# A change to a kernel

A Trainium2 kernel in raw Bass. Each change is traced through the code before it is run; then its result is given, and at the end why.

## The inputs

From the reference program:

~~~python
kernel_name = 'mk_lm_tower_d1_tok_ids1024_r4_bd65de'
~~~

The reference program's inputs, by name, type and shape:

~~~text
x: int32 [32, 128]
L0_tok_emb0: float32 [5000, 256]
L0_tok_emb1: float32 [10000, 64]
L0_tok_emb2: float32 [10000, 16]
L0_tok_emb3: float32 [7000, 4]
L0_tok_proj0: float32 [256, 256]
L0_tok_proj1: float32 [256, 64]
L0_tok_proj2: float32 [256, 16]
L0_tok_proj3: float32 [256, 4]
L0_attn_w1_w: float32 [256, 256]
L0_attn_w1_b: float32 [256]
L0_attn_v1_w: float32 [256, 256]
L0_attn_v1_b: float32 [256]
L0_attn_w2_w: float32 [256, 256]
L0_attn_w2_b: float32 [256]
L0_attn_conv_w: float32 [256, 1, 3]
L0_attn_A: float32 [256, 16]
L0_attn_B_ssm: float32 [256, 16]
L0_attn_C_ssm: float32 [256, 16]
L0_attn_D_ssm: float32 [256]
L0_ffn_t_emb: float32 [4, 256]
L0_ffn_sw1: float32 [256, 512]
L0_ffn_sb1: float32 [512]
L0_ffn_sw3: float32 [256, 512]
L0_ffn_sb3: float32 [512]
L0_ffn_sw2: float32 [512, 256]
L0_ffn_sb2: float32 [256]
L0_ffn_w1: float32 [8, 256, 256]
L0_ffn_b1: float32 [8, 256]
L0_ffn_w2: float32 [8, 256, 256]
L0_ffn_b2: float32 [8, 256]
~~~

## The kernel

This version passes the check below. Parts that the changes do not touch are left out, as marked.

~~~python
from contextlib import ExitStack
import concourse.bass as bass
from concourse import mybir
F32 = mybir.dt.float32
F32R = mybir.dt.float32r
F16 = mybir.dt.float16
I32 = mybir.dt.int32
ALU = mybir.AluOpType
ACT = mybir.ActivationFunctionType
AX_X = mybir.AxisListType.X
P = 128
BATCH, SEQ, D = 32, 128, 256
VOCAB = 32000
CAT = 384
KC = CAT // P
HALVES = D // P
RES = 8
GROUPS = BATCH * SEQ // (P * RES)
GTOK = P * RES
BLK = 512
STATES = 16
HS = 512
HR = 256
UNITS = 8
EMB_SCALE = float(D) ** 0.5
EPS = 1e-5
CH = 16
NQ = D // CH
TRIGHT, TLEFT = 4, 6
TRING = TRIGHT + TLEFT
YLEN = 256
PAIRS = CH // 2
HALF = SEQ // 2
C_W1B, C_V1B, C_CONV = 0, 2, 4
C_A, C_B, C_C, C_D = 10, 42, 74, 106
C_SB1, C_SB3, C_B1 = 108, 112, 116
NSMALL = 132
OLD, SHARED, NEW = range(3)
PLAN = [(OLD, 0, 0), (OLD, 1, 1), (SHARED, 0, 2), (SHARED, 1, 0), (SHARED, 2, 2), (SHARED, 3, 0), (NEW, 0, 2), (NEW, 1, 3)]
LEAD = 5
X1, V = range(2)
PROJ = [(X1, 0), (X1, 1), (V, 0), (X1, 2), (V, 1), (X1, 3), (V, 2), (V, 3)]
X1_AT = [PROJ.index((X1, g)) for g in range(4)]
def slot_of(r):
    return 3 * r % RES
def tower(nc, ids, table, small, rows, w_a, w_b, w_e, kernel_rows, h_rows, out):
    ctx = ExitStack()
    with ctx:
        _tower(nc, ctx, ids, table, small, rows, w_a, w_b, w_e, kernel_rows, h_rows, out)
def _tower(nc, ctx, ids, table, small, rows, w_a, w_b, w_e, kernel_rows, h_rows, out):
    def sem(name):
        return ctx.enter_context(nc.semaphore(name))
    def sb(stack, name, shape, dt, side):
        return stack.enter_context(nc.sbuf_tensor(name, shape, dt, side=side))
    R, L = "right", "left"
    v_sb = sb(ctx, "v_sb", [P, HALVES, BATCH * SEQ], F32, R)
    w2_hi = sb(ctx, "w2_hi", [P, HALVES, D], F32R, R)
    w2_lo = sb(ctx, "w2_lo", [P, HALVES, D], F32R, R)
# ... lines 59 to 62 left out
    ident = sb(ctx, "ident", [P, P], F32, R)
# ... lines 64 to 108 left out
    h_in = sb(ctx, "h_in", [P, 2, GROUPS, D], F32, L)
# ... lines 110 to 117 left out
    ssm_mem.close()
    h2_sb = sb(ctx, "h2_sb", [P, 2, GROUPS, D], F32, R)
    h2n = sb(ctx, "h2n", [P, 4, D], F32, R)
    h2nT_hi = sb(ctx, "h2nT_hi", [P, 2, HALVES, BLK], F32R, R)
    h2nT_lo = sb(ctx, "h2nT_lo", [P, 2, HALVES, BLK], F32R, R)
    hid_hi = sb(ctx, "hid_hi", [P, 4, BLK], F32R, R)
    hid_lo = sb(ctx, "hid_lo", [P, 4, BLK], F32R, R)
# ... lines 125 to 127 left out
    ps = [ctx.enter_context(nc.psum_tensor(f"ps{i}", [P, BLK], F32)) for i in range(8)]
    CATP, EMBP, HNP, XP, MM = ps[0:2], ps[2:4], ps[4], ps[5], ps[6:8]
# ... lines 130 to 186 left out
    h_back = [sem(f"h_back{s}") for s in range(2)]
    h_biased = sem("h_biased")
    zc_hi_done = sem("zc_hi_done")
    zc_lo_done = sem("zc_lo_done")
    w2_done = sem("w2_done")
    h2_done = sem("h2_done")
    stats2_done = sem("stats2_done")
    aggr2_done = sem("aggr2_done")
    eps2_done = sem("eps2_done")
    rstd2_done = sem("rstd2_done")
    h2n_done = sem("h2n_done")
    h2_biased = sem("h2_biased")
    tr2_done = sem("tr2_done")
    h2nT_hi_done = sem("h2nT_hi_done")
    h2nT_lo_done = sem("h2nT_lo_done")
    up_done = sem("up_done")
    act_done = sem("act_done")
# ... lines 204 to 210 left out
    def f32(ap):
        return ap.bitcast(F32)
    def need(eng, signal, count, passed=None, value=1):
        if isinstance(count, int):
            if count > 0:
                eng.wait_ge(signal, count)
            return
        if passed is not None:
            eng.compute_val(count)
            eng.wait_ge(passed, value)
        eng.wait_ge(signal, count)
    def phase_a(i):
        def there(back):
            return 0 <= i - back < GROUPS if isinstance(i, int) else True
        out_ = []
        def add(name, back, index):
            if there(back):
                out_.append((name, i - back if back else i, index))
        def behind(name, r, lag, positions=range(RES)):
            at = (r - 3 - lag) % RES
            if at in positions:
                add(name, 1 if r >= 3 + lag else 2, positions.index(at))
        for r in range(RES):
# ... lines 234 to 251 left out
            add("mm", 2, 5 + r) if r < 3 else add("mm", 1, r - 3)
        return out_
    def need_hn(eng, i, r):
        if isinstance(i, int) and i <= 0:
            if i == 0:
                eng.wait_ge(hn_first, r + 1)
        else:
            need(eng, hn_done, RES * (i - 1) + r + 1)
    def run_phase_a(eng, tasks):
        def body(i):
            for name, group, index in phase_a(i):
                if name in tasks:
                    tasks[name](group, index)
        body(0)
        body(1)
        with eng.Fori(2, GROUPS) as i:
            body(i)
        body(GROUPS)
        body(GROUPS + 1)
    K_FIRST = 1 + 2 * 5 + 1
    BIAS_STEPS = 1 + 2 * RES
    def hn_bank():
        return HNP[:, :].rearrange("c (r h p) -> c h p r", r=2, h=HALVES)
    def hnT_at(t, i, pair):
        v = t[:, bass.ds(i & 1, 1), :, :].rearrange("c o h (p r) -> c (o h) p r", r=RES)
        return v[:, :, :, 2 * pair:2 * pair + 2]
    def x_bank():
        return XP[:, :].rearrange("u (b c) -> u c b", b=4)
    def x_at(t, i, u):
        k, half = u // 2, u % 2
        return t[:, half * P:(half + 1) * P, bass.ds(8 * i + 4 * k, 4)]
    def toep(q):
        slot = q % TRING
        return toep_r[:, slot, :, :, :, :] if slot < TRIGHT else toep_l[:, slot - TRIGHT, :, :, :, :]
    def y_part(q, bank, w):
        v = ps[2 * (q % 2) + bank][:, :].rearrange("t (c w b) -> t b w c", w=2, b=BATCH)
        return v[:, :, w, :]
    def y_at(q, bank):
        first = q * CH + bank * CH // 2
        return y_sb[:, :, first:first + CH // 2]
    def yt_bank(u):
        return ps[4 * (1 - u // 8) + u % 4]
    def tr2_bank(e, g):
        bank = ps[5 if isinstance(e, int) and e == 0 and g % 2 else 7]
        return bank[:, 0:D].rearrange("c (h p) -> c h p", h=HALVES)
    def w2_bank(e, g):
        return ps[(4, 5, 6, 4)[g] if isinstance(e, int) and e == 0 else 6]
    def z_cols(e, g):
        r = (3 * e) & (RES - 1)
        v = v_sb[:, :, g * GTOK:(g + 1) * GTOK].rearrange("c h (p r) -> c h r p", r=RES)
        return v[:, :, bass.ds(r, 1), :].rearrange("c h o p -> c h (o p)")
    free = o_sb[:, :, :, :].rearrange("p a g c -> p (a g c)")
    raws = [raw_w2, stage[:, 2:4, :], stage[:, 1, :]] + [free[:, n * BLK:(n + 1) * BLK] for n in range(4)]
    raws += [stage[:, 0, :], stage[:, 2:4, :]]
    his = [w2_hi[:, :, :].rearrange("p k n -> p (k n)"), ex1_hi[:, :, :]] + [sw_hi[:, n, :] for n in range(6)]
    los = [w2_lo[:, :, :].rearrange("p k n -> p (k n)"), ex1_lo[:, :, :]] + [sw_lo[:, n, :] for n in range(6)]
    his, los = his + [ex0_hi[:, :, :]], los + [ex0_lo[:, :, :]]
    sources = [w_b[:, 0, :], w_e[RES - 1]] + [w_b[:, n, :] for n in range(1, 7)] + [w_e[0]]
    LO_BY = (1, 1, 0, 0, 0, 0, 0, 0, 1)
    PIECES = [(raws[n], his[n], los[n], piece_sem[n], 16, LO_BY[n], LO_BY[:n + 1].count(LO_BY[n]), sources[n])
              for n in range(9)]
    block = ctx.enter_context(nc.Block())
    @block.sync
    def _(sp):
        sp.dma_start(x_ids[:, :, :], ids.rearrange("(g p r) -> p g r", p=P, r=RES)).then_inc(ids_in, 16)
        sp.dma_start(vec[:, :], small).then_inc(vec_in, 16)
        sp.dma_start(raw_a[:, 0:KC * D], w_a[:, 0:KC * D]).then_inc(wa_in, 16)
        def h_store(i, r):
            need(sp, h_done, RES * i + r + 1, ids_in, 16)
            sp.dma_start(h_rows[slot_of(r), :, bass.ds(i, 1), :].rearrange("p o c -> p (o c)"),
                         h_ring[:, r % 4, :]).then_inc(h_stored[r % 4], 16)
        def h_load(e, par):
            sp.dma_start(h_in[:, par, :, :],
                         h_rows[bass.ds(e, 1), :, :, :].rearrange("o p g c -> (o p) g c")).then_inc(h_back[par], 16)
        def toep_part(q, h, t):
            src = bass.AP(kernel_rows.tensor, q * PAIRS * 2 * YLEN + 2 * (h * HALF + t),
                          [[2, HALF], [2 * YLEN, PAIRS], [1, 2 * (SEQ - t)]])
            dst = toep(q)[h::2, :, t:, :, :].rearrange("p j t c w -> p j (t c w)").bitcast(F32)
            sp.dma_start(dst, src).then_inc(toep_in[q % TRING], 16)
        def toep_load(q):
            toep_part(q, 0, HALF if q >= TRING else 0)
            toep_part(q, 1, 0)
        def piece_in(n):
            raw, _, _, signal, _, _, _, src = PIECES[n]
            sp.dma_start(raw, src).then_inc(signal, 16)
        for r in range(RES):
            h_store(0, r)
            if r == 0:
                sp.dma_start(raw_a[:, KC * D:], w_a[:, KC * D:]).then_inc(wa_in, 16)
                piece_in(0)
        sp.dma_start(bias_row[:, 0:1, :], bass.AP(rows.tensor, D, [[0, P], [D, 1], [1, D]])).then_inc(rows_in, 16)
        sp.dma_start(bias_e[:, :, :], bass.AP(rows.tensor, 2 * D, [[0, P], [D, RES], [1, D]])).then_inc(rows_in, 16)
        with sp.Fori(1, GROUPS - 1) as i:
            for r in range(RES):
# ... lines 346 to 365 left out
        def store(e, par):
            need(sp, o_done, GROUPS * e + GROUPS, ids_in, 16)
            r = (3 * e) & (RES - 1)
            dst = out.rearrange("(g p r) c -> r p g c", p=P, r=RES)
            sp.dma_start(dst[bass.ds(r, 1), :, :, :].rearrange("o p g c -> (o p) g c"),
                         o_sb[:, par, :, :]).then_inc(stored[par], 16)
        def piece_used(n):
            sp.wait_ge(w_lo_done[PIECES[n][5]], PIECES[n][6])
        sp.wait_ge(ssm_done, 2 * (TRING - 3))
        h_load(0, 0)
        sp.wait_ge(bias_step, BIAS_STEPS)
        sp.dma_start(w2_bias, bass.AP(rows.tensor, 0, [[0, P], [D, 1], [1, D]])).then_inc(rows_in, 16)
        piece_in(1)
        h_load(1, 1)
# ... lines 380 to 384 left out
        piece_in(8)
        sp.wait_ge(h2_done, GROUPS)
        h_load(2, 0)
        store(0, 0)
# ... lines 389 to 403 left out
    def _(pool):
        nc.gpsimd.memset(ident[:, :], 0.0).then_inc(ident_step, 1)
        nc.gpsimd.memset(zero[:, :], 0.0)
        nc.gpsimd.memset(minus_half[:, :], -0.5).then_inc(half_set, 1)
        nc.gpsimd.memset(x_pad[:, :, :, :], 0.0).then_inc(pad_zero, 1)
        nc.gpsimd.memset(k_row[:, :, :, :].rearrange("p n c w -> p (n c w)").bitcast(F32), 0.0).then_inc(row_zero, 1)
        def gather(i, r):
            n = RES * i + r
            if i:
                pool.wait_ge(cat_tr, n - RES + 1)
            else:
                pool.wait_ge(cat_zero, r + 1)
            if n == 0:
                pool.wait_ge(ids_in, 16)
            pool.indirect_dma_start(cat[:, r, :], None, table,
                                    bass.IndirectOffsetOnAxis(ap=x_ids[:, i, r:r + 1], axis=0),
                                    bounds_check=VOCAB - 1, oob_is_err=False).then_inc(gathered[r], 16)
        def power_pair(n, m):
            pool.wait_ge(eps_done, n // 2 + 1)
            nc.gpsimd.tensor_tensor(rstd[:, m:m + 2], rstd[:, m:m + 2], minus_half[:, :].broadcast_to([P, 2]),
                                    ALU.pow).then_inc(rstd_done, 2)
        def power_step(n, m, s_eps, s_rstd):
            need(pool, s_eps, n + 1, half_set)
            nc.gpsimd.tensor_tensor(rstd[:, m:m + 1], rstd[:, m:m + 1], minus_half[:, :], ALU.pow).then_inc(s_rstd, 1)
        k_steps = 0
        def k_link(ins):
            nonlocal k_steps
            k_steps += 1
            ins.then_inc(k_pool, 1)
        def double(k, first, n_states):
            n = 1 << k
            at = slice(first, first + n_states)
            by = abar[:, k, at].rearrange("p (s o) -> p s o", o=1).broadcast_to([P, n_states, n])
            k_link(nc.gpsimd.tensor_tensor(power[:, at, n:2 * n], power[:, at, 0:n], by, ALU.mult))
        def fold(half, first, width, keep):
            at = half * STATES + first
            k_link(nc.gpsimd.tensor_tensor(power[:, at:at + width, :], power[:, at:at + width, :],
                                           power[:, at + keep:at + keep + width, :], ALU.add))
        def kernel_step(n):
            halves = power[:, :, :].rearrange("p (h s) t -> p h s t", h=HALVES)
            row_hi, row_lo = [k_row[:, SEQ - 1:2 * SEQ - 1, :, w].rearrange("p t c -> p c t") for w in range(2)]
            if n == 0:
# ... lines 446 to 470 left out
        def piece_lo(n):
            src, hi, lo, _, _, _, _, _ = PIECES[n]
            pool.wait_ge(w_hi_done, n + 1)
            nc.gpsimd.tensor_tensor(lo, src, f32(hi), ALU.subtract).then_inc(w_lo_done[1], 1)
        def group(i):
            for r in range(RES):
                if i == GROUPS - 1 and r == 0:
                    piece_lo(0)
                if r % 2 == 0 and (r or i):
                    power_pair(RES * i + r - 2, (r - 2) % 4)
                if r + LEAD < RES:
# ... lines 482 to 504 left out
        def link(ins):
            nonlocal steps
            steps += 1
            ins.then_inc(bias_step, 1)
            pool.wait_ge(bias_step, steps)
# ... lines 510 to 516 left out
        def expert_in(n, par):
            x = (n + (RES - 1)) & (RES - 1)
            pool.dma_start(stage[:, 2 * par:2 * par + 2, :],
                           w_e[bass.ds(x, 1), :, :, :].rearrange("o p k n -> (o p) k n")).then_inc(ex_in[par], 16)
        def expert_split(n, par, times):
            to = 1 - par
            need(pool, ex_in[par], 16 * times - 16, half_set)
            nc.gpsimd.tensor_copy(ex_hi[to][:, :, :], stage[:, 2 * par:2 * par + 2, :]).then_inc(ex_hi_done, 1)
            need(pool, ex_hi_done, n - 1, half_set)
            nc.gpsimd.tensor_tensor(ex_lo[to][:, :, :], stage[:, 2 * par:2 * par + 2, :], f32(ex_hi[to][:, :, :]),
                                    ALU.subtract).then_inc(ex_done, 1)
            need(pool, ex_done, n - 1, half_set)
        def mixer_lo(e, g):
            need(pool, zc_hi_done, GROUPS * e + g + 1, half_set)
            nc.gpsimd.tensor_tensor(zc_lo[:, g, :, :], z_cols(e, g), f32(zc_hi[:, g, :, :]),
                                    ALU.subtract).then_inc(zc_lo_done, 1)
        def mixer_bias(e, par, g):
            need(pool, h2n_done, GROUPS * e + g + 1, half_set)
            at = h2_sb[:, par, g, :]
            nc.gpsimd.tensor_tensor(at, at, bias_e[:, bass.ds(e, 1), :].rearrange("p o c -> p (o c)"),
                                    ALU.add).then_inc(h2_biased, 1)
        def mixer_1():
# ... lines 539 to 542 left out
            for g in range(GROUPS):
                power_step(GROUPS + g, g, eps2_done, rstd2_done)
                if g < 2:
                    mixer_bias(0, 0, g + 2)
# ... lines 547 to 550 left out
        def mixer(e, par, times):
            mixer_lo(e, 0)
            mixer_lo(e, 1)
            for g in range(GROUPS):
                power_step(GROUPS * e + g, g, eps2_done, rstd2_done)
                if g == GROUPS - 1 and times is not None:
                    add_w2_bias(1 - par, times)
                mixer_bias(e, par, g)
                if g + 2 < GROUPS:
                    mixer_lo(e, g + 2)
        def add_w2_bias(par, times):
            need(pool, h_back[par], 16 * times, half_set)
            at = h_in[:, par, :, :]
            nc.gpsimd.tensor_tensor(at, at, w2_bias[:, :, :].broadcast_to([P, GROUPS, D]), ALU.add).then_inc(h_biased, 1)
        def slot(e, par, times, load=True, bias=True):
            if isinstance(e, int) and e == 0:
                mixer_1()
            else:
                mixer(e + 1, 1 - par, times if bias else None)
            if load:
                expert_in(e + 3, 1 - par)
            need(pool, l2_done, UNITS * e + 2, half_set)
            expert_split(e + 2, par, times)
# ... lines 574 to 579 left out
        for g in range(GROUPS):
            power_step(g, g, eps2_done, rstd2_done)
        pool.wait_ge(w_lo_done[0], LO_BY.count(0))
        expert_in(2, 0)
# ... lines 584 to 587 left out
        slot(5, 1, 4)
        slot(6, 0, 5, load=False, bias=False)
    @block.scalar
    def _(act):
        act.wait_ge(vec_in, 16)
        nc.scalar.activation(abar[:, 0, :], vec[:, C_A:C_A + 32], ACT.Sigmoid).then_inc(abar_done, 1)
        act.wait_ge(half_set, 1)
        nc.scalar.activation(warm_out[:, 0:1], zero[:, :], ACT.Silu)
        act.wait_ge(wa_in, 16)
        nc.scalar.copy(proj_hi[:, :, :].rearrange("p k n -> p (k n)"), raw_a[:, 0:KC * D]).then_inc(wa_hi, 1)
        def piece_hi(n):
            src, hi, _, signal, count, _, _, _ = PIECES[n]
            act.wait_ge(signal, count)
            nc.scalar.copy(hi, src).then_inc(w_hi_done, 1)
        def cat_hi(i, r):
            n = RES * i + r
            need(act, cat_tr, n + 1)
            nc.scalar.copy(catT_hi[:, r % 2, :, :].rearrange("p k n -> p (k n)"), CATP[r % 2][:, 0:CAT]).then_inc(catT_hi_done, 1)
        def h_out(i, r):
            n = RES * i + r
            need(act, emb_done, n + 1)
            uses = 2 * i + r // 4
            need(act, h_stored[r % 4], 16 * uses)
            need_hn(act, i - 1 if r < 4 else i, (r - 4) % RES)
            if isinstance(i, int) and n == 0:
                act.wait_ge(mask_step, 2)
            in_vocab = mask[:, bass.ds(i, 1), r:r + 1].rearrange("p o r -> p (o r)")
            nc.scalar.activation(h_ring[:, r % 4, :], EMBP[r % 2][:, 0:D], ACT.Identity, scale=in_vocab).then_inc(h_done, 1)
        def norm(i, r):
            if not isinstance(i, int) or i:
                return
            act.wait_ge(shift_done, r + 1)
            need(act, hn_turned, r // 2 - 1)
            nc.scalar.activation(hn[:, r % 4, :], h_ring[:, r % 4, :], ACT.Identity, bias=shift[:, r % 4:r % 4 + 1],
                                 scale=rstd[:, r % 4:r % 4 + 1]).then_inc(hn_first, 1)
            if r == 7:
                piece_hi(0)
            if r == 5:
                act.wait_ge(wa_in, 32)
                nc.scalar.copy(wv_hi[:, :, :, :].rearrange("p a k n -> p (a k n)"), raw_a[:, KC * D:]).then_inc(wa_hi, 1)
        def hn_hi(i, pair):
            need(act, hn_turned, 4 * i + pair + 1)
            nc.scalar.copy(hnT_at(hnT_hi, i, pair), hn_bank()).then_inc(hnT_hi_done, 1)
        def x_hi_part(i, u):
            need(act, x_turned, 4 * i + u + 1)
            nc.scalar.copy(x_at(x_hi, i, u), x_bank()).then_inc(x_hi_done, 1)
        def out_(i, at):
            kind, g = PROJ[at]
            need(act, mm_done, 8 * i + at + 1)
            k, half = g // 2, g % 2
            if kind == X1:
                need(act, sil_done, 4 * i + g - 1)
                src = MM[at % 2][:, :].rearrange("p (b t) -> p b t", t=SEQ)
                nc.scalar.activation(x_mid[:, g % 2, :, :], src, ACT.Identity, bias=mid_bias[:, half:half + 1],
# ... lines 642 to 648 left out
        def silu(i, g):
            need(act, conv_done, 4 * i + g + 1)
            by_half = x_sil[:, g, :, :].rearrange("c b (k h) -> c b h k", h=2)
            mid = x_mid[:, g % 2, :, :].rearrange("c b (h k) -> c b h k", h=2)
            nc.scalar.activation(by_half[:, :, ::-1, ::-1], mid, ACT.Silu).then_inc(sil_done, 1)
        act.wait_ge(pad_zero, 1)
        run_phase_a(act, {"cat": cat_hi, "emb": h_out, "norm": norm, "hn": hn_hi, "x": x_hi_part, "out": out_, "silu": silu})
        for q in range(NQ):
            if q == 1:
                act.wait_ge(rows_in, 32)
                nc.scalar.mul(bias_row[:, 0, :], bias_row[:, 0, :], 0.5).then_inc(bias_scaled, 1)
                nc.scalar.mul(bias_e[:, :, :].rearrange("p e c -> p (e c)"), bias_e[:, :, :].rearrange("p e c -> p (e c)"),
                              0.25).then_inc(bias_scaled, 1)
            for bank in range(2):
                act.wait_ge(ssm_done, 2 * q + bank + 1)
                nc.scalar.copy(y_at(q, bank), y_part(q, bank, 1)).then_inc(y_low, 1)
        act.wait_ge(ssm_done, 2 * NQ)
        piece_hi(1)
        def zc(e, g):
            n = GROUPS * e + g
            if isinstance(e, int) and e == 0:
                act.wait_ge(z_done, 8 + 2 * g + 2)
            need(act, w2_done, n - 3)
            nc.scalar.copy(zc_hi[:, g, :, :], z_cols(e, g)).then_inc(zc_hi_done, 1)
        def turn2_hi(e, par, g):
            need(act, tr2_done, GROUPS * e + g + 1)
            nc.scalar.copy(h2nT_hi[:, par, :, g * P:(g + 1) * P], tr2_bank(e, g)).then_inc(h2nT_hi_done, 1)
        def activate(e, n):
            kind, j, bank = PLAN[n]
            need(act, up_done, UNITS * e + n + 1)
            if kind == SHARED:
                nc.scalar.activation(act_out[:, n % 4, :], ps[bank][:, :], ACT.Silu,
                                     bias=vec[:, C_SB1 + j:C_SB1 + j + 1]).then_inc(act_done, 1)
            else:
                x = (e + (RES - 1)) & (RES - 1) if kind == OLD else e
                nc.scalar.activation(act_out[:, n % 4, :], ps[bank][:, :], ACT.Gelu,
                                     bias=vec[:, bass.ds(C_B1 + 2 * x + j, 1)]).then_inc(act_done, 1)
        def hidden_hi(e, n):
            kind, j, bank = PLAN[n]
            if kind == SHARED:
                need(act, gated, 4 * e + j + 1)
            else:
                need(act, act_done, UNITS * e + n + 1)
            nc.scalar.mul(hid_hi[:, n % 4, :], act_out[:, n % 4, :], 0.5 if kind == SHARED else 0.25).then_inc(hid_hi_done, 1)
        def slot(e, par, ahead, before):
            for n in range(UNITS):
                if ahead and 1 <= n <= 4:
                    zc(e + 1, n - 1)
                if n == 6:
                    nc.scalar.activation(warm_out[:, 1:2], zero[:, :], ACT.Gelu)
                activate(e, n)
                if n or before:
                    hidden_hi(*((e, n - 1) if n else (e - 1, UNITS - 1)))
                if ahead and 3 <= n <= 6:
                    turn2_hi(e + 1, 1 - par, n - 3)
        for g in range(GROUPS):
            zc(0, g)
        nc.scalar.activation(warm_out[:, 1:2], zero[:, :], ACT.Gelu)
        piece_hi(2)
        piece_hi(3)
        for g in range(GROUPS):
            turn2_hi(0, 0, g)
            piece_hi(4 + g)
        piece_hi(8)
        slot(0, 0, True, False)
        with act.Fori(0, 3) as i:
            slot(2 * i + 1, 1, True, True)
            slot(2 * i + 2, 0, True, True)
        slot(RES - 1, 1, False, True)
        hidden_hi(RES - 1, UNITS - 1)
    @block.vector
    def _(dve):
        for r in range(RES):
            nc.vector.memset(cat[:, r, :], 0.0).then_inc(cat_zero, 1)
        steps = 0
        def link(ins):
            nonlocal steps
            steps += 1
            ins.then_inc(k_step, 1)
            dve.wait_ge(k_step, steps)
        dve.wait_ge(ids_in, 16)
        all_ids = x_ids[:, :, :].rearrange("p g r -> p (g r)")
        all_mask = mask[:, :, :].rearrange("p g r -> p (g r)")
        nc.vector.tensor_scalar(all_mask, all_ids, float(VOCAB), EMB_SCALE, ALU.is_lt, ALU.mult).then_inc(mask_step, 1)
        dve.wait_ge(mask_step, 1)
        nc.vector.scalar_tensor_tensor(all_mask, all_ids, 0.0, all_mask, ALU.is_ge, ALU.mult).then_inc(mask_step, 1)
        dve.wait_ge(vec_in, 16)
        for half in range(HALVES):
            nc.vector.tensor_tensor(mid_bias[:, half:half + 1], vec[:, C_W1B + half:C_W1B + half + 1],
                                    vec[:, C_CONV + 3 * half + 1:C_CONV + 3 * half + 2], ALU.mult)
        link(nc.vector.tensor_tensor(power[:, :, 0], vec[:, C_B:C_B + 32], vec[:, C_C:C_C + 32], ALU.mult))
        dve.wait_ge(abar_done, 1)
        def square(k):
            link(nc.vector.tensor_tensor(abar[:, k + 1, :], abar[:, k, :], abar[:, k, :], ALU.mult))
        def double(k):
            n = 1 << k
            by = abar[:, k, :].rearrange("p (s o) -> p s o", o=1).broadcast_to([P, HALVES * STATES, n])
            link(nc.vector.tensor_tensor(power[:, :, n:2 * n], power[:, :, 0:n], by, ALU.mult))
            square(k)
        def last_square():
            square(5)
            assert steps == K_FIRST
        double(0)
        double(1)
        dve.wait_ge(wa_hi, 1)
# ... lines 754 to 756 left out
        def cat_lo(i, r):
            need(dve, catT_hi_done, RES * i + r + 1)
            nc.vector.tensor_tensor(catT_lo[:, r % 2, :, :].rearrange("p k n -> p (k n)"), CATP[r % 2][:, 0:CAT],
                                    f32(catT_hi[:, r % 2, :, :].rearrange("p k n -> p (k n)")),
                                    ALU.subtract).then_inc(catT_lo_done, 1)
            if isinstance(i, int) and RES * i + r in beside_cat:
                beside_cat[r]()
        def bn_stats(src, m, s_stats):
            nc.vector.bn_stats(stat[:, m, :], src).then_inc(s_stats, 1)
        def bn_aggr(n, m, s_stats, s_aggr):
            need(dve, s_stats, n + 1, pad_zero)
            nc.vector.bn_aggr(mv[:, m, :], stat[:, m, :]).then_inc(s_aggr, 1)
        def add_eps(n, m, s_aggr, s_eps):
            need(dve, s_aggr, n + 1)
            nc.vector.tensor_scalar(rstd[:, m:m + 1], mv[:, m, 1:2], EPS, None, ALU.add).then_inc(s_eps, 1)
        def normalize(n, src, dst, m, s_rstd, s_out):
            need(dve, s_rstd, n + 1)
            nc.vector.tensor_scalar(dst, src, mv[:, m, 0:1], rstd[:, m:m + 1], ALU.subtract, ALU.mult).then_inc(s_out, 1)
        def stats(i, r):
            n = RES * i + r
            need(dve, h_done, n + 1, pad_zero)
            bn_stats(h_ring[:, r % 4, :], r % 4, stats_done)
        def aggr(i, r):
            bn_aggr(RES * i + r, r % 4, stats_done, aggr_done)
        def eps(i, r):
            m = r % 4
            need(dve, aggr_done, RES * i + r + 2)
            nc.vector.tensor_scalar(rstd[:, m:m + 2], mv[:, m:m + 2, 1], EPS, None, ALU.add).then_inc(eps_done, 1)
        def norm(i, r):
            n = RES * i + r
            m = r % 4
            if isinstance(i, int) and i == 0:
                dve.wait_ge(rstd_done, n + 1)
                nc.vector.scalar_tensor_tensor(shift[:, m:m + 1], mv[:, m, 0:1], -1.0, rstd[:, m:m + 1], ALU.mult,
                                               ALU.mult).then_inc(shift_done, 1)
            else:
                normalize(n, h_ring[:, m, :], hn[:, m, :], m, rstd_done, hn_done)
        def hn_lo(i, pair):
            need(dve, hnT_hi_done, 4 * i + pair + 1)
            nc.vector.tensor_tensor(hnT_at(hnT_lo, i, pair), hn_bank(), f32(hnT_at(hnT_hi, i, pair)),
                                    ALU.subtract).then_inc(hnT_lo_done, 1)
        def x_lo_part(i, u):
            need(dve, x_hi_done, 4 * i + u + 1)
            nc.vector.tensor_tensor(x_at(x_lo, i, u), x_bank(), x_at(x_hi, i, u), ALU.subtract).then_inc(x_lo_done, 1)
        def conv_before(i, g):
            c = C_CONV + 3 * (g % 2)
            need(dve, mm_evac, 8 * i + X1_AT[g] + 1)
            nc.vector.scalar_tensor_tensor(x_mid[:, g % 2, :, :], x_pad[:, g % 2, :, 0:SEQ], vec[:, c:c + 1],
                                           x_mid[:, g % 2, :, :], ALU.mult, ALU.add).then_inc(conv_left, 1)
        def conv_after(i, g):
            c = C_CONV + 3 * (g % 2)
            need(dve, conv_left, 4 * i + g + 1)
            nc.vector.scalar_tensor_tensor(x_mid[:, g % 2, :, :], x_pad[:, g % 2, :, 2:SEQ + 2], vec[:, c + 2:c + 3],
                                           x_mid[:, g % 2, :, :], ALU.mult, ALU.add).then_inc(conv_done, 1)
        run_phase_a(dve, {"cat": cat_lo, "stats": stats, "norm": norm, "aggr": aggr, "conv_left": conv_before, "eps": eps,
                            "conv_right": conv_after, "hn": hn_lo, "x": x_lo_part})
        def piece_lo(n):
            src, hi, lo, _, _, _, _, _ = PIECES[n]
            dve.wait_ge(w_hi_done, n + 1)
            nc.vector.tensor_tensor(lo, src, f32(hi), ALU.subtract).then_inc(w_lo_done[0], 1)
        def z_part(u):
            half, k = u // 8, u % 8
            dve.wait_ge(yt_filled, u + 1)
            at = v_sb[:, half, k * BLK:(k + 1) * BLK]
            nc.vector.tensor_tensor(at, yt_bank(u)[:, :], at, ALU.mult).then_inc(z_done, 1)
        for q in range(NQ):
            for bank in range(2):
                dve.wait_ge(y_low, 2 * q + bank + 1)
                nc.vector.tensor_tensor(y_at(q, bank), y_part(q, bank, 0), y_at(q, bank), ALU.add).then_inc(y_done, 1)
            if q > NQ // 2:
                z_part(q - NQ // 2 - 1)
        z_part(NQ // 2 - 1)
        def mixer_out(e, par, g):
            n = GROUPS * e + g
            need(dve, w2_done, n + 1)
            need(dve, h_biased, e + 1)
            if g == 0:
                need(dve, o_done, GROUPS * (e - 1))
            at = h2_sb[:, par, g, :]
            nc.vector.tensor_tensor(at, w2_bank(e, g)[:, 0:D], h_in[:, par, g, :], ALU.add).then_inc(h2_done, 1)
            need(dve, h2_done, n + 1, pad_zero)
            bn_stats(at, g, stats2_done)
        def mixer_stats(e, g):
            n = GROUPS * e + g
            bn_aggr(n, g, stats2_done, aggr2_done)
            add_eps(n, g, aggr2_done, eps2_done)
        def mixer_norm(e, par, g):
            normalize(GROUPS * e + g, h2_sb[:, par, g, :], h2n[:, g, :], g, rstd2_done, h2n_done)
        def turn2_lo(e, par, g):
            need(dve, h2nT_hi_done, GROUPS * e + g + 1)
            nc.vector.tensor_tensor(h2nT_lo[:, par, :, g * P:(g + 1) * P], tr2_bank(e, g),
                                    f32(h2nT_hi[:, par, :, g * P:(g + 1) * P]), ALU.subtract).then_inc(h2nT_lo_done, 1)
        def gate(e, n):
            kind, j, bank = PLAN[n]
            if kind == SHARED:
                need(dve, act_done, UNITS * e + n + 1)
                nc.vector.scalar_tensor_tensor(act_out[:, n % 4, :], ps[bank + 1][:, :], vec[:, C_SB3 + j:C_SB3 + j + 1],
                                               act_out[:, n % 4, :], ALU.add, ALU.mult).then_inc(gated, 1)
        def hidden_lo(e, n):
            kind, j, bank = PLAN[n]
            need(dve, hid_hi_done, UNITS * e + n + 1)
            nc.vector.scalar_tensor_tensor(hid_lo[:, n % 4, :], act_out[:, n % 4, :], 0.5 if kind == SHARED else 0.25,
                                           f32(hid_hi[:, n % 4, :]), ALU.mult, ALU.subtract).then_inc(hid_lo_done, 1)
        def finish(e, par, times):
            last_slot = isinstance(e, int) and e == RES - 1
            if last_slot:
                dve.wait_ge(l2_half_done, 1)
            else:
                need(dve, l2_done, UNITS * e + UNITS)
            need(dve, h2_biased, GROUPS * e + GROUPS)
            need(dve, stored[par], times)
            for g in range(GROUPS):
                if last_slot and g == 2:
                    dve.wait_ge(l2_done, UNITS * RES)
                nc.vector.tensor_tensor(o_sb[:, par, g, :], ps[4 + g // 2][:, (g % 2) * D:(g % 2 + 1) * D],
                                        h2_sb[:, par, g, :], ALU.add).then_inc(o_done, 1)
        def slot(e, par, ahead, before, times=0):
            for n in range(UNITS):
                if n == 2 and before:
                    finish(e - 1, 1 - par, times)
                if ahead and 2 <= n <= 5:
                    mixer_out(e + 1, 1 - par, n - 2)
                    mixer_stats(e + 1, n - 2)
                gate(e, n)
                if n or before:
                    hidden_lo(*((e, n - 1) if n else (e - 1, UNITS - 1)))
                if ahead and 2 <= n <= 5:
                    mixer_norm(e + 1, 1 - par, n - 2)
                if ahead and 3 <= n <= 6:
                    turn2_lo(e + 1, 1 - par, n - 3)
        for u in range(8, 16):
            z_part(u)
        for g in range(GROUPS):
            mixer_out(0, 0, g)
            if g >= 1:
                mixer_norm(0, 0, g - 1)
            mixer_stats(0, g)
            if g >= 2:
                turn2_lo(0, 0, g - 2)
        piece_lo(2)
        mixer_norm(0, 0, 3)
        turn2_lo(0, 0, 2)
        piece_lo(3)
        turn2_lo(0, 0, 3)
        piece_lo(4)
        piece_lo(5)
        piece_lo(6)
        piece_lo(7)
        slot(0, 0, True, False)
        slot(1, 1, True, True)
        slot(2, 0, True, True)
        with dve.Fori(0, 2) as i:
            slot(2 * i + 3, 1, True, True, 16 * i + 16)
            slot(2 * i + 4, 0, True, True, 16 * i + 16)
        slot(RES - 1, 1, False, True, 16 * 3)
        hidden_lo(RES - 1, UNITS - 1)
        finish(RES - 1, 1, 16 * 3)
    @block.tensor
    def _(pe):
        def three(out_, hi, lo, rhs_hi, rhs_lo, start, stop, shared_bank=False):
            kw = {"skip_group_check": True} if shared_bank else {}
            nc.tensor.matmul(out_, hi, rhs_hi, start=start, stop=False, **kw)
            nc.tensor.matmul(out_, hi, rhs_lo, start=False, stop=False, **kw)
            return nc.tensor.matmul(out_, lo, rhs_hi, start=False, stop=stop, **kw)
        def cat_turn(i, r):
            need(pe, gathered[r], 16 * (i + 1))
            need(pe, catT_lo_done, RES * i + r - 1)
            for k in range(KC):
                last = nc.tensor.transpose(CATP[r % 2][:, k * P:(k + 1) * P], cat[:, r, k * P:(k + 1) * P], ident[:, :])
            last.then_inc(cat_tr, 1)
        def embed(i, r):
            n = RES * i + r
            need(pe, catT_lo_done, n + 1)
            need(pe, h_done, n - 1)
            if isinstance(i, int) and n == 0:
                pe.wait_ge(wa_lo, 1)
            for k in range(KC):
                last = three(EMBP[r % 2][:, 0:D], catT_hi[:, r % 2, k, :], catT_lo[:, r % 2, k, :],
                             proj_hi[:, k, :], proj_lo[:, k, :], k == 0, k == KC - 1)
            last.then_inc(emb_done, 1)
        def hn_turn(i, pair):
            need_hn(pe, i, 2 * pair + 1)
            need(pe, hnT_lo_done, 4 * i + pair)
            for r in range(2):
                for half in range(HALVES):
                    at = (r * HALVES + half) * P
                    last = nc.tensor.transpose(HNP[:, at:at + P], hn[:, (2 * pair + r) % 4, half * P:(half + 1) * P],
                                               ident[:, :])
            last.then_inc(hn_turned, 1)
        def x_turn(i, u, last_one=False):
            if isinstance(i, int) and i == GROUPS - 1 and u == 3 and not last_one:
                return
            need(pe, sil_done, 4 * i + u + 1)
            need(pe, x_lo_done, 4 * i + u)
            for b in range(4):
                last = nc.tensor.transpose(XP[:, b * P:(b + 1) * P], x_sil[:, u, b, :], ident[:, :])
            last.then_inc(x_turned, 1)
        def project(i, at):
# ... lines 955 to 957 left out
            need(pe, mm_evac, 8 * i + at - 1)
            if isinstance(i, int) and i == 0 and at == 0:
                pe.wait_ge(wv_lo_done, 2)
            for kk in range(HALVES):
                x_parts = [t[:, bass.ds(i & 1, 1), kk, k * BLK:(k + 1) * BLK].rearrange("p o n -> p (o n)")
                           for t in (hnT_hi, hnT_lo)]
                last = three(MM[at % 2][:, :], wv_hi[:, which, kk, half * P:(half + 1) * P],
                             wv_lo[:, which, kk, half * P:(half + 1) * P], *x_parts, kk == 0, kk == HALVES - 1)
            last.then_inc(mm_done, 1)
        pe.wait_ge(ident_step, 2)
        run_phase_a(pe, {"cat": cat_turn, "emb": embed, "hn": hn_turn, "x": x_turn, "mm": project})
        def y_turn(u):
            half, k = u // 8, u % 8
            if k >= 4:
                pe.wait_ge(z_done, u - 3)
            for b in range(4):
                last = nc.tensor.transpose(yt_bank(u)[:, b * P:(b + 1) * P],
                                           y_sb[:, 4 * k + b, half * P:(half + 1) * P], ident[:, :])
            last.then_inc(yt_filled, 1)
        pe.wait_ge(x_lo_done, 15)
        pe.wait_ge(h_done, RES * GROUPS)
        for q in range(NQ):
            loads = q // TRING
            pe.wait_ge(toep_in[q % TRING], 32 * (1 + loads))
            for j in range(CH):
                c = q * CH + j
                bank, k = j // (CH // 2), j % (CH // 2)
                if k == 0 and q >= 2:
                    pe.wait_ge(y_done, 2 * (q - 2) + bank + 1)
                at = ps[2 * (q % 2) + bank][:, k * 2 * BATCH:(k + 1) * 2 * BATCH]
                t_hi, t_lo = toep(q)[:, j // 2, :, j % 2, 0], toep(q)[:, j // 2, :, j % 2, 1]
                nc.tensor.matmul(at, t_hi, x_sb[:, c, :, :].rearrange("u w b -> u (w b)"), start=True, stop=False,
                                 skip_group_check=True)
                last = nc.tensor.matmul(at[:, 0:BATCH], t_lo, x_hi[:, c, :], start=False, stop=True,
                                        skip_group_check=True)
                if k == CH // 2 - 1:
                    last.then_inc(ssm_done, 1)
            if q == 0:
                x_turn(GROUPS - 1, 3, last_one=True)
            if q == NQ // 2 - 1:
                pe.wait_ge(x_lo_done, 16)
            if q >= NQ // 2:
                if q == NQ // 2:
                    pe.wait_ge(y_done, NQ)
                y_turn(q - NQ // 2)
        def mixer_mm(e, g):
            n = GROUPS * e + g
            need(pe, zc_lo_done, n + 1)
            if isinstance(e, int) and e == 0:
                need(pe, h2_done, g - 2)
            else:
                need(pe, h2_done, n)
            for k in range(HALVES):
                last = three(w2_bank(e, g)[:, 0:D], zc_hi[:, g, k, :], zc_lo[:, g, k, :],
                             w2_hi[:, k, :], w2_lo[:, k, :], k == 0, k == HALVES - 1)
            last.then_inc(w2_done, 1)
        def mixer_turn(e, g):
            n = GROUPS * e + g
            need(pe, h2n_done, n + 1)
            if isinstance(e, int) and e == 0:
                need(pe, h2nT_lo_done, g - 1)
                need(pe, h2_done, 2)
            else:
                need(pe, h2nT_lo_done, n)
            for half in range(HALVES):
                last = nc.tensor.transpose(tr2_bank(e, g)[:, half, :], h2n[:, g, half * P:(half + 1) * P],
                                           ident[:, :])
            last.then_inc(tr2_done, 1)
        def free_banks(e, n):
            acts, gates = {0: (0, None), 1: (None, 0), 2: (0, None), 3: (2, None), 4: (3, 1), 5: (4, 2), 6: (5, None),
                           7: (None, 3)}[n]
            if acts is not None:
                need(pe, act_done, UNITS * e + acts)
            if gates is not None:
                need(pe, gated, 4 * e + gates)
        def hidden(e, par, n):
            kind, j, bank = PLAN[n]
            free_banks(e, n)
            if kind == NEW and j == 0:
                need(pe, ex_done, e)
            for which in range(2 if kind == SHARED else 1):
                for k in range(HALVES):
                    if kind == SHARED:
                        w_hi = sw_hi[:, 2 * which + k, j * P:(j + 1) * P]
                        w_lo = sw_lo[:, 2 * which + k, j * P:(j + 1) * P]
                    else:
                        m = par if kind == NEW else 1 - par
                        at = slice(k * HR + j * P, k * HR + (j + 1) * P)
                        w_hi, w_lo = ex_hi[m][:, 0, at], ex_lo[m][:, 0, at]
                    last = three(ps[bank + which][:, :], w_hi, w_lo, h2nT_hi[:, par, k, :], h2nT_lo[:, par, k, :],
                                 k == 0, k == HALVES - 1)
            last.then_inc(up_done, 1)
        def second(e, par, n):
            kind, j, bank = PLAN[n]
            need(pe, hid_lo_done, UNITS * e + n + 1)
            if n == 0:
                need(pe, o_done, GROUPS * e)
            if n == 2 and isinstance(e, int) and e == 0:
                pe.wait_ge(w_lo_done[0], LO_BY.count(0))
            if kind == SHARED:
                at = slice(j % 2 * D, (j % 2 + 1) * D)
                w_hi, w_lo = sw_hi[:, 4 + j // 2, at], sw_lo[:, 4 + j // 2, at]
            else:
                m = par if kind == NEW else 1 - par
                w_hi, w_lo = ex_hi[m][:, 1, j * D:(j + 1) * D], ex_lo[m][:, 1, j * D:(j + 1) * D]
            for g in range(GROUPS):
                last = three(ps[4 + g // 2][:, (g % 2) * D:(g % 2 + 1) * D], hid_hi[:, n % 4, g * P:(g + 1) * P],
                             hid_lo[:, n % 4, g * P:(g + 1) * P], w_hi, w_lo, n == 0 and g % 2 == 0, n == UNITS - 1,
                             shared_bank=True)
                if isinstance(e, int) and e == RES - 1 and n == UNITS - 1 and g == 1:
                    last.then_inc(l2_half_done, 1)
            last.then_inc(l2_done, 1)
        def slot(e, par, ahead, before):
            need(pe, h2nT_lo_done, GROUPS * e + GROUPS)
            first_use = {0: (1,), 2: (5,), 6: (8,)} if isinstance(e, int) and e == 0 else {}
            for n in range(UNITS):
                for piece in first_use.get(n, ()):
                    pe.wait_ge(w_lo_done[PIECES[piece][5]], PIECES[piece][6])
                hidden(e, par, n)
                if ahead and 3 <= n <= 6:
                    mixer_turn(e + 1, n - 3)
                if n >= 2:
                    second(e, par, n - 2)
                elif before:
                    second(e - 1, 1 - par, UNITS - 2 + n)
                if ahead and 1 <= n <= 4:
                    mixer_mm(e + 1, n - 1)
# ... lines 1085 to 1090 left out
        for g in range(GROUPS):
            mixer_turn(0, g)
        slot(0, 0, True, False)
        with pe.Fori(0, 3) as i:
            slot(2 * i + 1, 1, True, True)
            slot(2 * i + 2, 0, True, True)
        slot(RES - 1, 1, False, True)
        second(RES - 1, 1, UNITS - 2)
        second(RES - 1, 1, UNITS - 1)
def kernel(**inputs):
# ... lines 1101 to 1105 left out
    def tiles(w):
        k, n = w.shape
        return np.ascontiguousarray(w.reshape(k // P, P, n).transpose(1, 0, 2).reshape(P, -1))
    def cols(v):
        v = v.reshape(-1, P, v.size // v.shape[0] if v.ndim > 1 else 1)
        return v.transpose(1, 0, 2).reshape(P, -1)
    def pairs(v):
        return v.reshape(P, -1)
    table = np.zeros((VOCAB, CAT), np.float32)
    proj = np.zeros((CAT, D), np.float32)
# ... lines 1116 to 1131 left out
    arrays = {k: np.ascontiguousarray(v) for k, v in arrays.items()}
    nc = bacc.Bacc("TRN2", target_bir_lowering=False, num_devices=1)
    args = [nc.dram_tensor(f"{k}_dram", v.shape, mb.dt.from_np(v.dtype), kind="ExternalInput").ap()
            for k, v in arrays.items()]
    scratch = nc.dram_tensor("kernel_rows_dram", (P, 2 * YLEN), F32, kind="Internal").ap()
    h_rows = nc.dram_tensor("h_rows_dram", (RES, P, GROUPS, D), F32, kind="Internal").ap()
    out = nc.dram_tensor("out_dram", (BATCH * SEQ, D), F32, kind="ExternalOutput").ap()
    tower(nc, *args, scratch, h_rows, out)
    r = run(nc, [{f"{k}_dram": v for k, v in arrays.items()}], core_ids=[0])
    return r.results[0]["out_dram"].reshape(BATCH, SEQ, D)
~~~

## The check

Each version is built for the chip and then run in the instruction-level simulator with its race detector on. The run must end, and the outputs must be finite and agree with the reference within bounds. A version can fail by a data race, a semaphore race, a deadlock, NaN or inf, wrong values, a read of memory that it has not written, or a refusal by the build. The simulator fills memory that was never written with NaN and refuses most reads of bytes that still belong to an earlier tile. The race detector takes semaphore waits and drains, with what follows from them, as order. Queue order serves between TensorE's matmuls and transposes, except in the row-tile case below; on another engine it does not order a compute instruction's write after an earlier compute instruction's read, whatever the distance. It also counts as data races, when nothing orders them, two engines on one PSUM bank and 32-partition quadrant, reads included; two matmuls from different row tiles of one tiling mode into one bank and quadrant; and two Pool instructions in which different Q7 cores both read or both write the same 16 partitions, the cores being counted from each operand's start partition. A wait on an engine's compute instruction covers its earlier compute instructions. Most reads of SBUF or PSUM bytes last written under another tensor's name are refused, padding included.

## Change 1, to the kernel above

~~~diff
--- before.py
+++ after.py
@@ -292,10 +292,11 @@
     def yt_bank(u):
         return ps[4 * (1 - u // 8) + u % 4]
     def tr2_bank(e, g):
-        bank = ps[5 if isinstance(e, int) and e == 0 and g % 2 else 7]
-        return bank[:, 0:D].rearrange("c (h p) -> c h p", h=HALVES)
+        first = isinstance(e, int) and e == 0
+        bank = ps[g if first else 7][:, 0:D]
+        return bank.rearrange("c (h p) -> c h p", h=HALVES)
     def w2_bank(e, g):
-        return ps[(4, 5, 6, 4)[g] if isinstance(e, int) and e == 0 else 6]
+        return ps[4 + g if isinstance(e, int) and e == 0 else 6]
     def z_cols(e, g):
         r = (3 * e) & (RES - 1)
         v = v_sb[:, :, g * GTOK:(g + 1) * GTOK].rearrange("c h (p r) -> c h r p", r=RES)
@@ -701,6 +702,9 @@
                     hidden_hi(*((e, n - 1) if n else (e - 1, UNITS - 1)))
                 if ahead and 3 <= n <= 6:
                     turn2_hi(e + 1, 1 - par, n - 3)
+        def h2_first(g):
+            act.wait_ge(h2n_done, g + 1)
+            nc.scalar.copy(h2_sb[:, 0, g, :], w2_bank(0, g)[:, 0:D]).then_inc(h2_done, 1)
         for g in range(GROUPS):
             zc(0, g)
         nc.scalar.activation(warm_out[:, 1:2], zero[:, :], ACT.Gelu)
@@ -708,6 +712,7 @@
         piece_hi(3)
         for g in range(GROUPS):
             turn2_hi(0, 0, g)
+            h2_first(g)
             piece_hi(4 + g)
         piece_hi(8)
         slot(0, 0, True, False)
@@ -886,15 +891,20 @@
                     turn2_lo(e + 1, 1 - par, n - 3)
         for u in range(8, 16):
             z_part(u)
+        def stats_first(g):
+            dve.wait_ge(w2_done, g + 1)
+            bn_stats(w2_bank(0, g)[:, 0:D], g, stats2_done)
+        def norm_first(g):
+            normalize(g, w2_bank(0, g)[:, 0:D], h2n[:, g, :], g, rstd2_done, h2n_done)
         for g in range(GROUPS):
-            mixer_out(0, 0, g)
+            stats_first(g)
             if g >= 1:
-                mixer_norm(0, 0, g - 1)
+                norm_first(g - 1)
             mixer_stats(0, g)
             if g >= 2:
                 turn2_lo(0, 0, g - 2)
         piece_lo(2)
-        mixer_norm(0, 0, 3)
+        norm_first(3)
         turn2_lo(0, 0, 2)
         piece_lo(3)
         turn2_lo(0, 0, 3)
@@ -1002,22 +1012,22 @@
                 y_turn(q - NQ // 2)
         def mixer_mm(e, g):
             n = GROUPS * e + g
-            need(pe, zc_lo_done, n + 1)
-            if isinstance(e, int) and e == 0:
-                need(pe, h2_done, g - 2)
+            first = isinstance(e, int) and e == 0
+            if first:
+                pe.wait_ge(h_biased, 1)
+                nc.tensor.matmul(w2_bank(0, g)[:, 0:D], ident[:, :], h_in[:, 0, g, :], start=True, stop=False)
+                pe.wait_ge(zc_lo_done, g + 1)
             else:
+                need(pe, zc_lo_done, n + 1)
                 need(pe, h2_done, n)
             for k in range(HALVES):
                 last = three(w2_bank(e, g)[:, 0:D], zc_hi[:, g, k, :], zc_lo[:, g, k, :],
-                             w2_hi[:, k, :], w2_lo[:, k, :], k == 0, k == HALVES - 1)
+                             w2_hi[:, k, :], w2_lo[:, k, :], k == 0 and not first, k == HALVES - 1)
             last.then_inc(w2_done, 1)
         def mixer_turn(e, g):
             n = GROUPS * e + g
             need(pe, h2n_done, n + 1)
-            if isinstance(e, int) and e == 0:
-                need(pe, h2nT_lo_done, g - 1)
-                need(pe, h2_done, 2)
-            else:
+            if not isinstance(e, int) or e:
                 need(pe, h2nT_lo_done, n)
             for half in range(HALVES):
                 last = nc.tensor.transpose(tr2_bank(e, g)[:, half, :], h2n[:, g, half * P:(half + 1) * P],
~~~

### Trace

1. The hunks in order.
   - `tr2_bank(0, g)` becomes ps[g], banks 0 to 3 (was 7, 5, 7, 5). `w2_bank(0, g)` becomes ps[4+g], banks 4 to 7 (was 4, 5, 6, 4). Other experts keep 7 and 6.
   - ScalarE gains `h2_first(g)`: wait `h2n_done` g+1, copy ps[4+g] to `h2_sb[:, 0, g, :]`, increment `h2_done`. It runs between `turn2_hi(0, 0, g)` and `piece_hi(4 + g)`.
   - VectorE loses `mixer_out(0, 0, g)`. `stats_first` and `norm_first` read ps[4+g] directly.
   - TensorE: `mixer_mm(0, g)` waits `h_biased` 1, multiplies `ident` by `h_in[:, 0, g, :]` with start=True, then waits `zc_lo_done` g+1 and accumulates. The `h2_done` wait goes.
   - `mixer_turn(0, g)` loses its waits on `h2nT_lo_done` and `h2_done`.

2. Value and legality. `ident` and `h_in` are both F32 in SBUF, and the output is [128, 256] fp32, 1 KiB of one bank. The product is ident.T @ h_in = h_in. The start flag clears the bank's bits. For k=0 the expression `k == 0 and not first` is False, so six matmuls add, and the last has stop=True. The Trainium skill's PSUM page says a matmul without the flag adds where the bit is set, and the identity matmul has set it on all 256 columns. The sum is z@w2 + h_in with bias, which is what `mixer_out` formed.

3. Does the identity matmul overwrite ps[4+g] while z products are still read there? It now precedes the `zc_lo_done` wait. `yt_bank(u)` is ps[4+u%4] for u=0 to 7, read by `z_part(0..7)`. TensorE's `y_turn(15)` has k=7 and waits `z_done` 12; `z_part` runs in u order on VectorE, so the eight readers are finished. The calls of `y_turn(8..15)` and `mixer_mm(0, g)` are in left-out lines 1085 to 1090. `zc(0, 3)` needs `z_done` 16, and therefore every turn, before `mixer_mm(0, 3)` can finish; the turns thus come ahead of at least that last one. The usual order, turns first, closes this.

4. Is `h_in[:, 0]` ready, and when is it reloaded? `h_biased` 1 is raised by Pool's `add_w2_bias`, the increment the old VectorE code waited for. The reload `h_load(2, 0)` follows sync's wait for `h2_done` 4. That is raised by `h2_first(3)`, after `h2n_done` 4, after `stats_first(3)`, after `w2_done` 4, which covers the identity matmuls. Ordered.

5. Banks 0 to 3 for the transposes. `mixer_turn(0, 0)` waits `h2n_done` 1. `norm_first(0)` comes after `z_part(8..15)` on VectorE, and a wait covers earlier instructions, so the last readers of ps[0..3] are done. Each g has its own bank, so the removed waits guarded nothing that remains. ScalarE reads with `turn2_hi`, and VectorE's `turn2_lo` waits `h2nT_hi_done` g+1, so the two reads do not meet. The first `hidden` write to ps[0] follows the slot's wait for `h2nT_lo_done` 4, after all those reads.

6. Banks 4 to 7: do VectorE and ScalarE collide? `bn_stats` and `normalize` of g both precede `h2n_done` g+1, and `h2_first(g)` waits for that. VectorE's next reads are in other banks. Each instruction takes one PSUM tensor; `mv` and `rstd` are SBUF scalars.
   Later writers: `mixer_mm(1, 0)` writes ps[6] after `need(pe, h2_done, 4)`, which covers all four ScalarE copies. It is issued in `slot` at n=1. `second(0, 0, 0)` to ps[4..5] at n=2 and `mixer_turn(1, 0)` to ps[7] at n=3 follow on TensorE.

7. `h2_done` has two incrementing engines: can VectorE's increment meet a wait meant for ScalarE's? VectorE's first is `mixer_out(1, 1, 0)`, which needs `w2_done` 5. `mixer_mm(1, 0)` raises that only after `h2_done` 4. So 1 to 4 are ScalarE's alone and 5 onward VectorE's. Sync's wait for 4 and VectorE's own wait for 5 are unambiguous.

8. Pool's `mixer_bias(0, 0, g)` updates `h2_sb[:, 0, g, :]` in place and waits only for `h2n_done` g+1, yet ScalarE now writes those bytes after that same count. Is this a race? The g=2 and g=3 calls stand in `mixer_1`, behind `power_step(4, ...)`, which needs `eps2_done` 5, from `mixer_stats(1, 0)` after `w2_done` 5, after `h2_done` 4. Those are ordered.
   The g=0 and g=1 calls are not printed; `mixer_1` is partly left out. Before `slot(0, ...)`, however, Pool has `pool.wait_ge(w_lo_done[0], LO_BY.count(0))`. LO_BY has six zeros, indices 2 to 7, so the wait needs VectorE's `piece_lo(7)`, which waits `w_hi_done` 8, ScalarE's `piece_hi(7)`. ScalarE issues that after `h2_first(3)`, and a wait covers an engine's earlier instructions. Anything in `mixer_1` is therefore after all four copies.

9. Other users of `h2_sb[:, 0]`. `finish(0)` waits `h2_biased` 4. `mixer_out(2, 0, g)` waits `o_done` 4 as printed. `h2_sb` reuses space freed by `ssm_mem.close()`; the old first writer was ordered by `w2_done`, and the ScalarE one inherits that through `h2n_done`.

10. Is there a cycle? TensorE's four `mixer_mm` depend on `h_biased`, zc and z. VectorE g=2 runs `turn2_lo(0, 0, 0)`, needing `turn2_hi(0)`, needing `norm_first(0)` at g=1. At g=3 `turn2_lo(1)` needs ScalarE past `h2_first(0)` and `piece_hi(4)`, whose input sync loads ahead of its `h2_done` wait as far as printed (lines 380 to 384 are left out). `h2_first(3)` needs `norm_first(3)`, which comes after `piece_lo(2)`, needing `w_hi_done` 3, raised before the turns. `norm_first(3)` needs `power_step(3)` from Pool, ahead of Pool's `w_lo_done` wait. Each chain ends.

11. Weighing: no fault was found. The riskiest new access is the ScalarE write of `h2_sb[:, 0, g, :]` beside Pool's in-place bias, closed by `pool.wait_ge(w_lo_done[0], LO_BY.count(0))` together with `piece_hi(7)` standing after `h2_first(3)`. What is left rests on unseen lines 1085 to 1090 and those of `mixer_1`. The forecast is a pass.

Verdict before the run: it passes the check (chance of passing: 88 in 100).

### Result

The version passed the check. It also gave the right result on a Trainium2 chip.

## Why change 1 passed

A near version failed with a data race:

~~~text
PsumBankConflict: PSUM bank conflict (core 0): Activation READ(ps4) and the earlier DVE READ(ps4) both use PSUM bank 4, partitions 0-31, and nothing orders them: the earlier instruction is DVE instruction #282 and engine Activation is only synchronized with DVE instructions through #281.
Prior Instruction I-2606 : DVE BNStats wait:S[w2_done]>=1 out=[dt.float32@stat_set:[[24, 128], [1, 6]]] in=[dt.float32@ps4_set:[[512, 128], [1, 256]]]  update:S[stats2_done]++1
Current Instruction I-1547 : ACT TensorCopy wait:S[w2_done]>=1 out=[dt.float32@h2_sb_set:[[2048, 128], [1, 256]]] in=[dt.float32@ps4_set:[[512, 128], [1, 256]]]  update:S[h2_done]++1
~~~

From that version to this one:

~~~diff
--- before.py
+++ after.py
@@ -294,5 +294,5 @@
     def tr2_bank(e, g):
         first = isinstance(e, int) and e == 0
-        bank = ps[4 + g][:, D:2 * D] if first else ps[7][:, 0:D]
+        bank = ps[g if first else 7][:, 0:D]
         return bank.rearrange("c (h p) -> c h p", h=HALVES)
     def w2_bank(e, g):
@@ -704,18 +704,15 @@
                     turn2_hi(e + 1, 1 - par, n - 3)
         def h2_first(g):
-            act.wait_ge(w2_done, g + 1)
+            act.wait_ge(h2n_done, g + 1)
             nc.scalar.copy(h2_sb[:, 0, g, :], w2_bank(0, g)[:, 0:D]).then_inc(h2_done, 1)
         for g in range(GROUPS):
             zc(0, g)
-        h2_first(0)
         nc.scalar.activation(warm_out[:, 1:2], zero[:, :], ACT.Gelu)
-        h2_first(1)
         piece_hi(2)
+        piece_hi(3)
         for g in range(GROUPS):
             turn2_hi(0, 0, g)
-            if g < 2:
-                h2_first(2 + g)
-            piece_hi(3 + g)
-        piece_hi(7)
+            h2_first(g)
+            piece_hi(4 + g)
         piece_hi(8)
         slot(0, 0, True, False)
~~~

Once the sum is complete, ps[4+g] has two engine readers: VectorE (`bn_stats`, then `normalize`) and ScalarE (the copy in `h2_first`). Both need the matmuls to finish, but `w2_done` orders neither reader against the other. The check counts two reads of one bank and quadrant as a conflict, and the Trainium skill's PSUM page reports ScalarE-read with VectorE-read raising the collision error on trn2.

The line that states the needed order is `act.wait_ge(h2n_done, g + 1)`. `norm_first(g)` raises that count as VectorE's last read of the bank, after `stats_first(g)` on the same engine, and a wait covers the engine's earlier instructions.

The near version had `act.wait_ge(w2_done, g + 1)` there. Its message names exactly this pair on ps4: the VectorE `BNStats` and the ScalarE `TensorCopy` both wait `S[w2_done]>=1`. In the passing version the place of the copy gives the same order a second time: `turn2_hi(0, 0, g)` stands before `h2_first(g)` and waits for `tr2_done` g+1, which TensorE raises only after its own wait for `h2n_done` g+1. The near version had neither: its `h2_first(0)` and `h2_first(1)` ran before any `turn2_hi`, and `h2_first(2 + g)` ran behind `turn2_hi(0, 0, g)` only.

The added ScalarE write to `h2_sb` is safe beside Pool's bias because Pool waits for `w_lo_done[0]` to reach 6, behind `piece_hi(7)` and so behind `h2_first(3)`.

The trace in hindsight. The forecast was right. Step 6 decided it: `bn_stats` and `normalize` both come before `h2n_done` g+1, for which the copy waits, and the near version broke exactly there. Step 11 ranked the Pool bias as riskier, but step 8 had closed that.

Recounted: `y_turn(15)` waits 12, `zc(0, 3)` waits 16, six zeros in `LO_BY`, `w_hi_done` 8 for piece 7, `h2_done` 4 then 5.

Step 3 leaned on left-out lines for the place of `y_turn(8..15)`, ending with "the usual order". Steps 8 and 10 leaned on the hidden part of `mixer_1`, the call of `slot(0, ...)` and the hidden loads. The pass settles those doubts for the check, and the chip gave the right result.

To carry over. When a PSUM result gains a second reader on another engine, make that reader wait for a count raised after the first reader's last read of the bank. The matmul's completion count orders both after the write but not against each other.
